# A change to a kernel

A Trainium2 kernel in Tile. Each change is traced through the code before it is run; then its result is given, and at the end why.

## The inputs

From the reference program:

~~~python
kernel_name = 'mk_decoder_postln_d1_seqx_r2_418d53'
~~~

The reference program's inputs, by name, type and shape:

~~~text
x: float32 [4, 1024, 512]
ctx_1024: float32 [4, 64, 512]
L0_attn_norm1_w: float32 [512]
L0_attn_norm2_w: float32 [512]
L0_attn_in_proj_w: float32 [2048, 512]
L0_attn_conv_w: float32 [1024, 1, 4]
L0_attn_conv_b: float32 [1024]
L0_attn_x_proj_w: float32 [64, 1024]
L0_attn_dt_proj_w: float32 [1024, 32]
L0_attn_dt_proj_b: float32 [1024]
L0_attn_A_log: float32 [1024, 16]
L0_attn_D: float32 [1024]
L0_attn_out_proj_w: float32 [512, 1024]
L0_attn_w1: float32 [2048, 512]
L0_attn_w2: float32 [2048, 512]
L0_attn_w3: float32 [512, 2048]
L0_xattn_Wq: float32 [512, 512]
L0_xattn_bq: float32 [512]
L0_xattn_Wk: float32 [512, 512]
L0_xattn_bk: float32 [512]
L0_xattn_Wv: float32 [512, 512]
L0_xattn_bv: float32 [512]
L0_xattn_Wo: float32 [512, 512]
L0_xattn_bo: float32 [512]
L0_xattn_w1: float32 [64, 3]
L0_xattn_b1: float32 [64]
L0_xattn_w2: float32 [64, 64]
L0_xattn_b2: float32 [64]
L0_xattn_w3: float32 [1, 64]
L0_xattn_b3: float32 [1]
L0_ffn_W: float32 [512, 512]
L0_ffn_b: float32 [512]
L0_ffn_R: float32 [8, 512]
L0_ffn_A: float32 [8, 16, 512]
L0_ffn_B: float32 [8, 512, 16]
~~~

## The kernel

This version passes the check below. Parts that the changes do not touch are left out, as marked.

~~~python
import math
from contextlib import ExitStack
import numpy as np
import concourse.bass as bass
import concourse.tile as tile
from concourse import mybir
from concourse.masks import make_identity
F32 = mybir.dt.float32
F32R = mybir.dt.float32r
I32 = mybir.dt.int32
AF = mybir.ActivationFunctionType
ALU = mybir.AluOpType
AX = mybir.AxisListType
PSUM = bass.MemoryType.PSUM
DRAM = bass.MemoryType.DRAM
P = 128
B, L, D = 4, 1024, 512
N = B * L
KD = D // P
DI, KI = 1024, 8
NS = 16
DTR = 32
T = 512
NT = T // P
NC = N // T
FF, KF = 2048, 16
# ... lines 27 to 53 left out
CP = {
# ... lines 55 to 82 left out
    "A": {
# ... lines 84 to 89 left out
        "project_add": [11.9255, 12.6361], "moments": [12.2801, 12.8953], "norm_r": 13.9379,
        "norm_x": [15.3091, 15.6071], "turn": [15.9897, 16.0545], "turn_hi": [16.6463, 16.7919],
# ... lines 92 to 95 left out
        "lora_add": [25.8719, 26.843], "moments2": [27.7427, 28.6662], "norm_r2": 29.8869,
        "norm_x2": [31.4522, 32.0695],
    },
    "V": -1.8160467800000006,
}
EARLY = ('load', 'keys', 'turn', 'turn_hi', 'turn_lo', 'query', 'query_add', 'query_hi', 'query_lo')
LATE = ('score', 'less_max', 'exps', 'sum', 'square', 'sum2')
DE = (1, 1, 1, 2, 3)
# ... lines 104 to 113 stand in the diff
    "f": (2, 2),
# ... lines 115 to 125 stand in the diff
V_N1, V_N2, V_CW, V_CB, V_DTB, V_D, V_BQ, V_BK = 0, 4, 8, 40, 48, 56, 64, 68
V_ALL = 72
def f32(t):
    return t.bitcast(F32)
def split(nc, hi, lo, x, eng=None):
    nc.scalar.copy(hi, x)
    (eng or nc.vector).tensor_tensor(lo, x, f32(hi), ALU.subtract)
def mm3(nc, ps, s, m, start, stop, **kw):
    nc.tensor.matmul(ps, s[0], m[0], start=start, stop=False, **kw)
    nc.tensor.matmul(ps, s[0], m[1], start=False, stop=False, **kw)
    nc.tensor.matmul(ps, s[1], m[0], start=False, stop=stop, **kw)
# ... lines 137 to 146 left out
def rsqrt_v(nc, pool, out, v, tag):
# ... lines 148 to 150 left out
    nc.vector.tensor_scalar(w.bitcast(I32), v.bitcast(I32), 1, None, ALU.logical_shift_right)
    nc.vector.tensor_scalar(
        r.bitcast(I32), w.bitcast(I32), -1.0, float(0x5F3759DF), ALU.mult, ALU.add
    )
    nc.vector.tensor_scalar(v, v, -0.5, None, ALU.mult)
    for i in range(3):
        nc.vector.tensor_tensor(w, r, r, ALU.mult)
        nc.vector.tensor_tensor(w, w, v, ALU.mult)
        nc.vector.scalar_tensor_tensor(out if i == 2 else r, w, 1.5, r, ALU.add, ALU.mult)
def rsqrt_p(nc, pool, out, v, tag):
# ... lines 161 to 169 stand in the diff
        nc.gpsimd.tensor_tensor(w, w, v, ALU.mult)
        nc.gpsimd.tensor_scalar(w, w, -0.5, 1.5, ALU.mult, ALU.add)
        nc.gpsimd.tensor_tensor(out if i == 2 else r, r, w, ALU.mult)
def moment(nc, pool, mv, x, tag):
    six = pool.tile([P, 6], F32, tag=tag + "six", name="six")
    nc.vector.bn_stats(six, x)
    nc.vector.bn_aggr(mv, six)
# ... lines 177 to 190 left out
def layer_norm(nc, pool, x, tag, rsqrt=rsqrt):
# ... lines 192 to 197 left out
    for t in range(n):
        nc.vector.tensor_scalar(
            x[:, t], x[:, t], mv[:, t, 0:1], r[:, t : t + 1], ALU.subtract, ALU.mult
# ... lines 201 to 203 left out
def steps(units):
    for u in units:
        u()
        yield
def weave(*streams):
    streams = list(streams)
    while streams:
        for s in list(streams):
            if next(s, streams) is streams:
                streams.remove(s)
def open_pool(tc, name, bufs, **kw):
    return tc.tile_pool(name=name, bufs=bufs, reuse_waits="tile", **kw)
# ... lines 216 to 220 left out
class InOrder:
    def __init__(self, tc, engine, last=None):
        self.tc, self.engine, self.last = tc, engine, {} if last is None else last
    def __getattr__(self, name):
# ... lines 225 to 229 left out
        def issue(*args, **kw):
            ins = f(*args, **kw)
            before = self.last.get(ins.ins.engine)
            if before is not None:
# ... lines 234 to 243 left out
class Slots:
    def __init__(self):
        self.now, self.due = 0, {}
    def at(self, d, phase, f, *args):
        self.due.setdefault((self.now + d, phase), []).append(lambda: f(*args))
    def run(self, phase):
        for f in self.due.pop((self.now, phase), ()):
            f()
def in_proj(nc, pp, w, at, xn):
    ps = pp.tile([P, T], F32, tag="mm", name="ps_in")
    for k in range(KD):
        s = slice(at, at + P)
        mm3(
# ... lines 257 to 260 left out
def put(nc, dr, c, jp, q, src):
    nc.sync.dma_start(dr["pk"][c][jp][:, :, q], src)
def mamba_in(tc, cn, a, dr, sx):
    pin = InOrder(tc, tc.nc)
    nc = pin
    ident, pvec = cn["ident"], cn["pvec"]
    slots = Slots()
    at, run = slots.at, slots.run
    with ExitStack() as ctx:
        up = sx.enter_context(open_pool(tc, "a_u", bufs=8, side="right"))
        pd = sx.enter_context(open_pool(tc, "a_pd", bufs=2, space=PSUM, side="right"))
        wp = ctx.enter_context(open_pool(tc, "a_w", bufs=1))
        xp = ctx.enter_context(open_pool(tc, "a_x", bufs=1))
        tp = ctx.enter_context(open_pool(tc, "a_t", bufs=2))
        sm = ctx.enter_context(open_pool(tc, "a_sm", bufs=2))
        pw = ctx.enter_context(open_pool(tc, "a_pw", bufs=2))
        qp = ctx.enter_context(open_pool(tc, "a_q", bufs=1, space=PSUM))
        pp = ctx.enter_context(open_pool(tc, "a_p", bufs=5, space=PSUM))
        wu = [wp.tile([P, KD, DI], F32R, tag=f"wu{i}", name=f"wu{i}") for i in range(2)]
        wz = [wp.tile([P, KD, DI], F32R, tag=f"wz{i}", name=f"wz{i}") for i in range(2)]
        wxp = [wp.tile([P, KI, P], F32R, tag=f"wxp{i}", name=f"wxp{i}") for i in range(2)]
        halo = wp.tile([P, KI, 3], F32, tag="halo", name="halo")
        wdt = up.tile([3 * DTR, DI], F32R, tag="wdt", name="wdt", bufs=1)
        def vec(at, n=1):
            return pvec[:, at : at + n]
        def load_in(w, base, half, engs):
            for k in range(KD):
                at = slice(base + half * 512, base + half * 512 + 512)
                s = slice(half * 512, half * 512 + 512)
# ... lines 290 to 293 left out
        def load_small(pool):
            nc = tc.nc
            for j in range(KI):
                w = pool.tile([P, DTR + 2 * NS], F32, tag="wx", name="wx", bufs=2)
# ... lines 298 to 301 left out
                    w[:, 0:DTR].unsqueeze(1).to_broadcast([P, 3, DTR]), 0.5, None, ALU.mult,
                )
                nc.vector.tensor_scalar(f[:, 96:112], w[:, 32:48], 0.25, None, ALU.mult)
                nc.vector.tensor_scalar(f[:, 112:128], w[:, 48:64], 0.5, None, ALU.mult)
                split(nc, wxp[0][:, j], wxp[1][:, j], f)
            w = pool.tile([3 * DTR, DI], F32, tag="wd", name="wd")
            for i in range(3):
# ... lines 309 to 316 stand in the diff
                for i, w in enumerate(("w1", "w2")):
                    later.append((a[w][:, k, at_f], dr["w12"][f][:, i, :, k]))
        class Weight:
            def __init__(self, src, dst):
                n = src.shape[-1]
                w = pw.tile([P, 512], F32, tag="pw", name="pw", bufs=2)[:, 0:n]
                nc.sync.dma_start(w, src)
                at(*AP["wh"], self.hi, w, n)
                at(*AP["wl"], self.lo, w, dst)
            def hi(self, w, n):
                self.pt = pw.tile([P, 2, 512], F32R, tag="pt", name="pt", bufs=1)[:, :, 0:n]
                nc.scalar.copy(self.pt[:, 0], w)
            def lo(self, w, dst):
                nc.gpsimd.tensor_tensor(self.pt[:, 1], w, f32(self.pt[:, 0]), ALU.subtract)
                nc.sync.dma_start(dst, f32(self.pt))
        class Step:
            def __init__(self, c):
                self.c, self.u, self.us, self.qr, self.xn = c, {}, {}, {}, ([], [])
                self.x = xp.tile([P, NT, D], F32, tag="x", name="x")
                nc.sync.dma_start(self.x, tokens(a["x"], c))
            def moments(self, t):
                if t == 0:
                    self.mv = sm.tile([P, NT, 2], F32, tag="nmv", name="mv")
# ... lines 340 to 346 left out
            def turn(self, k):
                ps = pp.tile([P, T], F32, tag="mm", name="ps_t")
                for t in range(NT):
                    nc.tensor.transpose(
                        ps[:, t * P : (t + 1) * P], self.x[:, t, k * P : (k + 1) * P], ident
# ... lines 352 to 354 left out
            def turn_hi(self, k, ps):
                for i in range(2):
                    self.xn[i].append(xp.tile([P, T], F32R, tag=f"xn{i}", name=f"xn{i}", bufs=6))
                nc.scalar.activation(self.xn[0][k], ps, AF.Copy, scale=vec(V_N1 + k))
            def turn_lo(self, k, ps):
                nc.vector.scalar_tensor_tensor(
                    self.xn[1][k], ps, vec(V_N1 + k), f32(self.xn[0][k]), ALU.mult, ALU.subtract
                )
            def conv(self, j):
                ps = in_proj(nc, pp, wu, j * P, self.xn)
# ... lines 365 to 372 left out
            def conv_start(self, j, ps, cv):
                cv.append(tp.tile([P, T], F32, tag="cv", name="cv", bufs=2))
# ... lines 375 to 381 left out
            def u_hi(self, j):
                self.us[j] = tp.tile([P, 2, T], F32R, tag="us", name="us", bufs=2)
                nc.scalar.copy(self.us[j][:, 0], self.u[j // 2][:, j % 2])
            def u_lo(self, j):
                us = self.us[j]
                nc.gpsimd.tensor_tensor(
                    us[:, 1], self.u[j // 2][:, j % 2], f32(us[:, 0]), ALU.subtract
                )
            def conv_taps(self, j, ps, cv):
# ... lines 391 to 397 left out
                if self.c % 2 == 0:
                    nc.scalar.copy(halo[:, j], ps[:, T - 3 :])
# ... lines 400 to 405 left out
            def conv_end(self, j, cv):
                u = self.u[j // 2][:, j % 2]
                nc.vector.scalar_tensor_tensor(u, u, 1.0, cv[0], ALU.add, ALU.mult)
                if j % 2:
                    put(nc, dr, self.c, j // 2, 2, self.u[j // 2])
            def x_proj(self, j):
# ... lines 412 to 414 left out
                mm3(
                    nc, self.xp, (wxp[0][:, j], wxp[1][:, j]), (us[:, 0], us[:, 1]),
                    j == 0, j == KI - 1,
                )
                if j == KI - 1:
                    at(1, 0, self.project)
                    at(1, 0, self.project_rest)
                    for b in range(KI):
                        at(*AP["b"][b], self.dt, b)
            def gate(self, j):
                ps = in_proj(nc, pp, wz, j * P, self.xn)
# ... lines 426 to 428 left out
            def gate_tanh(self, j, z, ps):
                z.append(tp.tile([P, T], F32, tag="z", name="z", bufs=2))
                nc.scalar.activation(z[0], ps, AF.Tanh, scale=0.5)
            def gate_end(self, j, z, ps):
                nc.vector.scalar_tensor_tensor(z[0], z[0], 1.0, ps, ALU.add, ALU.mult)
                nc.sync.dma_start(dr["pk"][self.c][j // 2][:, j % 2, 3], z[0])
            def project(self):
                self.pr = sp.tile([3 * DTR, T], F32R, tag="pr", name="pr", bufs=1)
                nc.scalar.copy(self.pr, self.xp[0:96])
                self.bc = sp.tile([P, T], F32, tag="bc", name="bc", bufs=1)
                nc.scalar.copy(self.bc, self.xp)
                nc.sync.dma_start(dr["b"][self.c], self.bc[96:112])
                at(2, 0, self.turn_c)
            def turn_c(self):
                ps = pp.tile([P, NT, P], F32, tag="mm", name="ps_c")
                for t in range(NT):
                    nc.tensor.transpose(ps[:, t], self.bc[:, t * P : (t + 1) * P], ident)
                at(0, 1, self.put_c, ps)
            def put_c(self, ps):
                ct = self.bc[:, 0 : NT * NS].rearrange("p (t n) -> p t n", n=NS)
                nc.scalar.copy(ct, ps[:, :, 112:128])
                nc.sync.dma_start(dr["c"][self.c], ct)
            def project_rest(self):
                nc.vector.tensor_tensor(
                    self.pr[32:64], self.xp[32:64], f32(self.pr[32:64]), ALU.subtract
                )
            def dt(self, j):
                g, i = divmod(j, 2 * 2)
# ... lines 457 to 467 left out
                if i == 2 * 2 - 1:
                    at(*AP["d4"], self.dt_log, g)
                    for jp in range(2):
                        at(*AP["d5"][jp], self.dt_sum, 2 * g + jp)
                        at(*AP["d6"][jp], self.dt_u, 2 * g + jp)
            def dt_add(self, e, r):
                nc.gpsimd.tensor_tensor(r, r, e[0], ALU.add)
            def dt_exp(self, j, ps, e, r):
                e.append(sp.tile([P, T], F32, tag="e", name="e", bufs=3))
# ... lines 477 to 480 left out
            def dt_round(self, e, q):
                (e,) = e
                nc.vector.tensor_scalar(q, e, 1.0, -1.0, ALU.add, ALU.add)
                nc.vector.tensor_tensor(e, e, q, ALU.subtract)
# ... lines 485 to 487 left out
            def pair(self, jp):
                return (t[:, jp % 2 * 2 : jp % 2 * 2 + 2] for t in self.qr[jp // 2])
            def dt_sum(self, jp):
                q, r = self.pair(jp)
                nc.vector.tensor_tensor(r, r, q, ALU.add)
                put(nc, dr, self.c, jp, 0, r)
            def dt_u(self, jp):
                q, r = self.pair(jp)
                nc.gpsimd.tensor_tensor(q, r, self.u.pop(jp), ALU.mult)
                put(nc, dr, self.c, jp, 1, q)
        def slot(c, j):
            run(0)
            if c < NC:
                now[0].conv(j)
            run(1)
            if c < NC:
                now[0].gate(j)
            run(2)
            if c < NC:
                if j == 0 and c + 1 < NC:
                    n = now[1] = Step(c + 1)
                    for t in range(NT):
# ... lines 510 to 514 left out
                if later and (c, j) >= WS:
                    Weight(*later.pop(0))
                if j == KI - 1:
                    now.pop(0)
                    now.append(None)
            run(3)
            slots.now += 1
        nc = tc.nc
        now = [Step(0), None]
        for t in range(NT):
            now[0].moments(t)
        now[0].scale()
        for t in range(NT):
            now[0].normed(t)
        for k in range(KD):
            now[0].turn(k)
            for d in range(2):
                for i in range(4):
                    run(i)
                slots.now += 1
        load_in(wu, 0, 0, [nc.vector])
        load_in(wu, 0, 1, [nc.vector, nc.gpsimd])
        with open_pool(tc, "a_ws", bufs=1) as ws:
            load_small(ws)
        sp = sx.enter_context(open_pool(tc, "a_sp", bufs=2, side="right"))
        nc = pin
        for c in range(NC):
            for j in range(KI):
# ... lines 543 to 545 left out
        assert not later
# ... lines 547 to 550 left out
    def rest():
        n = 12
        while slots.due:
            slot(NC, n)
            n += 1
            yield
    return rest()
def scan_mlp(tc, cn, a, dr, before, bx, then):
    pin = InOrder(tc, tc.nc)
    nc = pin
    ident = cn["ident"]
# ... lines 562 to 568 stand in the diff
        yp = sx.enter_context(open_pool(tc, "b_y", bufs=2))
# ... lines 570 to 576 stand in the diff
                self.g, self.n = divmod(k, NS)
                self.c, self.half = divmod(self.g, 2)
                self.first = self.c % (L // T) == 0
                self.da = {}
            def load(self, jp, q):
                pk = pks[self.g, jp, q] = kp.tile([P, 2, T], F32, tag=f"pk{q}", name=f"pk{q}")
                nc.sync.dma_start(pk, dr["pk"][self.c][2 * self.half + jp][:, :, q])
            def load_c(self):
                if self.half == 0:
                    cts[self.c] = bp.tile([P, NT, NS], F32, tag="c", name="c", bufs=2)
                    nc.sync.dma_start(cts[self.c], dr["c"][self.c])
            def load_b(self):
                bs[self.k] = bp.tile([P, 1, T], F32, tag="b", name="b")
                nc.sync.dma_start(
                    bs[self.k], dr["b"][self.c][self.n : self.n + 1].partition_broadcast(P)
                )
            def times_b(self, jp):
                if jp == 0:
                    self.hs = dp.tile([P, GJ, T], F32, tag="hs", name="hs")
                nc.gpsimd.tensor_tensor(
                    self.hs[:, 2 * jp : 2 * jp + 2], pks[self.g, jp, 1],
                    bs[self.k].to_broadcast([P, 2, T]), ALU.mult,
                )
            def exp(self, i):
                j = GJ * self.half + i
                self.da[i] = pd.tile([P, T], F32, tag="da", name="da")
                nc.scalar.activation(
                    self.da[i], pks[self.g, i // 2, 0][:, i % 2], AF.Exp,
                    scale=cn["aneg"][:, j, self.n : self.n + 1],
                )
            def scan(self, i):
                j, h = GJ * self.half + i, self.hs[:, i]
# ... lines 609 to 612 left out
            def carry(self):
                if self.first:
                    j = GJ * self.half
                    nc.scalar.copy(carry[:, j : j + GJ, self.n], self.hs[:, :, T - 1])
            def turn(self, t):
                self.ps = ph.tile([P, GJ, P], F32, tag="h", name="ps_h")
                for i in range(GJ):
                    nc.tensor.transpose(self.ps[:, i], self.hs[:, i, t * P : (t + 1) * P], ident)
            def times_c(self, t):
                c = cts[self.c][:, t, self.n : self.n + 1]
                ps = self.ps.rearrange("p i d -> p (i d)")
# ... lines 624 to 634 stand in the diff
            def load_uz(self, i, eng):
                jp, jj = divmod(GJ * self.half + i, 2)
                uz = uzs[self.g, i] = yp.tile([P, 2, T], F32, tag="uz", name="uz")
                eng.dma_start(uz, dr["pk"][self.c][jp][:, jj, 2:4])
            def end(self):
                for i in range(GJ):
# ... lines 641 to 655 stand in the diff
                nc.vector.scalar_tensor_tensor(
                    y[1], uzs[self.g, i][:, 0], cn["dhalf"][:, GJ * self.half + i :][:, 0:1], y[0],
                    ALU.mult, ALU.add,
# ... lines 659 to 673 stand in the diff
            for f in due.pop((now[0], phase), ()):
                f()
        class Mlp:
            def __init__(self, c):
                self.c = c
                self.h = xp.tile([P, NT, D], F32, tag="h", name="h", bufs=2)
                nc.sync.dma_start(self.h, tokens(a["x"], c))
                self.ws, self.ps, self.gs = {}, {}, {}
            def out_proj(self):
                self.ss = sm.tile([P, NT], F32, tag="ss", name="ss")
# ... lines 684 to 725 stand in the diff
            def norm_x(self, t):
                nc.scalar.activation(
                    self.hn[t], self.hn[t], AF.Copy, scale=self.r[:, t : t + 1]
                )
            def norm_add(self, t):
                nc.gpsimd.tensor_tensor(self.h[:, t], self.h[:, t], self.hn[t], ALU.add)
            def turns(self):
                yield from until(self.ready)
                for k in range(KD):
                    self.turn(k)
                    yield 1
            def turn(self, k):
# ... lines 738 to 741 left out
                ps = pp.tile([P, T], F32, tag="mm", name="ps_t")
                for t in range(NT):
                    nc.tensor.transpose(
                        ps[:, t * P : (t + 1) * P],
                        self.hn[t][:, k * P : (k + 1) * P], ident,
                    )
                at(*NP["u"], self.turn_hi, k, ps)
                at(*NP["l"], self.turn_lo, k, ps)
# ... lines 750 to 752 left out
            def turn_lo(self, k, ps):
                w = cn["pvec"][:, V_N2 + k : V_N2 + k + 1]
                nc.vector.scalar_tensor_tensor(
                    self.xn[1][:, k], ps, w, f32(self.xn[0][:, k]), ALU.mult, ALU.subtract
                )
            def product(self, f, i):
                if i == 0:
                    w3 = wp.tile([P, 2, D], F32R, tag="w3", name="w3", bufs=6)
                    nc.sync.dma_start(f32(w3), dr["w3"][f])
                    self.ws[f] = w3
# ... lines 763 to 766 left out
                w = wp.tile([P, 2, KD, P], F32R, tag="w12", name="w12")
                nc.sync.dma_start(
                    f32(w), dr["w12"][f // 4][:, i, :, :, f % 4 * P : (f % 4 + 1) * P]
                )
                self.ps[f, i] = pp.tile([P, T], F32, tag="mm", name="ps_ab")
                for k in range(KD):
                    mm3(
# ... lines 774 to 776 left out
                    if k < KD - 1:
                        yield 1
                for s in range(2) if i == 0 else range(2, 5):
                    at(*NP["g"][s], self.gate, f, s)
                yield 1
            def gate(self, f, i):
# ... lines 783 to 785 left out
                elif i == 1:
# ... lines 787 to 789 left out
                elif i == 2:
                    nc.vector.tensor_tensor(g, g, self.ps[f, 1], ALU.mult)
                elif i == 3:
                    nc.scalar.copy(s[:, 0], g)
                else:
                    nc.gpsimd.tensor_tensor(s[:, 1], g, f32(s[:, 0]), ALU.subtract)
            def out(self, q):
                fs = range(q * FG, (q + 1) * FG)
                if q == KF // FG - 1:
                    self.end()
                for t in range(NT):
                    s = slice(t * P, (t + 1) * P)
                    ps = pp.tile([P, D], F32, tag="mm", name="ps_m")
                    for f in fs:
                        g, w3 = self.gs[f][1], self.ws[f]
                        mm3(
                            nc, ps, (g[:, 0, s], g[:, 1, s]), (w3[:, 0], w3[:, 1]),
                            f == fs[0], f == fs[-1],
                        )
                        if f == fs[-1]:
                            at(*NP["f"], self.sum_x, t, ps)
                            if q == KF // FG - 1:
                                at(*NP["m"], self.end_moment, t)
                                if t == NT - 1:
                                    at(*NP["q"], self.end_r)
# ... lines 815 to 829 stand in the diff
                    yield from other.turns()
                else:
                    yield from until(now[0] + 4)
                yield from self.out(KF // FG - 1)
                return other
            def sum_x(self, t, ps):
                nc.vector.scalar_tensor_tensor(
                    self.h[:, t], ps, 0.5, self.h[:, t], ALU.mult, ALU.add
                )
            def end(self):
                self.mv = sm.tile([P, NT, 2], F32, tag="nmv", name="mv")
                self.r = sm.tile([P, NT], F32, tag="nrs", name="ln_r")
                self.nb = sm.tile([P, NT], F32, tag="nb", name="nb")
            def end_moment(self, t):
                moment(nc, sm, self.mv[:, t], self.h[:, t], "n")
            def end_r(self):
                eng, rsqrt = (nc.vector, rsqrt_v) if self.c == NC - 1 else (nc.gpsimd, rsqrt_p)
                v = sm.tile([P, NT], F32, tag="nv", name="ln_v")
# ... lines 848 to 851 left out
            def end_x(self, t):
# ... lines 853 to 862 left out
                if t == NT - 1:
                    nc.sync.dma_start(tokens(dr["x1"][self.c], 0), self.h)
        n = NC * 2 * NS
        all_steps = [Step(k) for k in range(n)]
        due, now = {}, [0]
        def step(k):
            return all_steps[k] if 0 <= k < n else None
# ... lines 870 to 877 stand in the diff
                    after.load(jp, i)
                if (k % NS, q) == (8, 0):
                    after.load_c()
            if q == 1 and this and this.n == 12:
                this.load_uz(0, nc.sync)
                this.load_uz(1, nc.sync)
            if before:
# ... lines 885 to 887 left out
            run(1)
            other()
            run(2)
# ... lines 891 to 893 left out
            if ahead:
                ahead.exp((q + 2) % GJ)
            if before:
                before.times_c(q)
                if q == GJ - 1 and before.n == NS - 1:
                    before.end()
            if nxt and q < 2:
                nxt.times_b(q)
            run(3)
            now[0] += 1
        for jp in range(2):
# ... lines 905 to 911 stand in the diff
        for i in range(2):
            step(0).exp(i)
        for k in range(2 * NS):
            for q in range(GJ):
                quarter(k, q, lambda: q % 2 or next(before, None))
        assert next(before, 0) == 0
        bx.close()
        wp = ctx.enter_context(open_pool(tc, "b_w", bufs=5, side="right"))
        xp = ctx.enter_context(open_pool(tc, "b_x", bufs=1, side="right"))
        gp = ctx.enter_context(open_pool(tc, "b_g", bufs=2, side="right"))
        sm = ctx.enter_context(open_pool(tc, "b_sm", bufs=2, side="right"))
        pp = ctx.enter_context(open_pool(tc, "b_p", bufs=3, space=PSUM, side="right"))
        def until(slot):
            while now[0] < slot:
                yield 0
# ... lines 927 to 929 left out
                had[0] += rate
                while had[0] >= 1:
                    had[0] -= 1
                    if not next(gen, 0):
                        had[0] = 0.0
            return go
        def first(mlp):
            yield from mlp.out_proj()
            yield from mlp.turns()
        def stream():
            yield from until(GJ * 2 * NS + 15)
            mlp = Mlp(0)
            yield from first(mlp)
            for c in range(NC - 1):
                mlp = yield from mlp.run((lambda: Mlp(c + 1)) if c < NC - 2 else None)
        def last():
            mlp = Mlp(NC - 1)
            yield from first(mlp)
            yield from mlp.run()
        gen = stream()
        m = paced(gen, 1.9)
        for k in range(2 * NS, n + 2):
            for q in range(GJ):
                quarter(k, q, m)
        def alone(gen, rate=2):
            more = True
            while more is not None or due:
                run(0)
                run(1)
# ... lines 959 to 962 left out
                run(2)
                run(3)
                now[0] += 1
                if now[0] % 2:
                    yield
        for _ in alone(gen):
            pass
        sx.close()
        weave(alone(last()), then(pin, pp))
class Attention:
    TA = 256
    def __init__(self, tc, cn, a, dr, out):
        self.tc, self.nc, self.cn, self.a, self.dr, self.out = tc, tc.nc, cn, a, dr, out
        self.events, self.done, self.pn, self.pa, self.count = [], {}, None, None, 0
    def pool(self, ctx, name, bufs, **kw):
        return ctx.enter_context(open_pool(self.tc, name, bufs, **kw))
    def constants(self, cp):
# ... lines 980 to 1003 left out
        for r in (0, 32):
            nc.vector.tensor_copy(
                self.back[r : r + 16].rearrange("p a (b c) -> p (a b) c", c=DK),
                self.cn["ident"][r : r + 16, r : r + 16].unsqueeze(2).to_broadcast([16, H, DK]),
            )
        nc.gpsimd.memset(f32(self.kbd), 0.0)
    def start(self, ctx, pin, mm):
        self.pin, self.mm = pin, mm
        nc, a, dr, pvec = self.nc, self.a, self.dr, self.cn["pvec"]
        cp = self.pool(ctx, "c_c", 1)
        self.wq = wq = [cp.tile([P, KD, D], F32R, tag=f"wq{i}", name=f"wq{i}") for i in range(2)]
# ... lines 1015 to 1019 left out
        for _ in range(7):
            yield
        with ExitStack() as kx:
            kv = self.pool(kx, "c_kv", 1)
            ctx2 = kv.tile([P, KD, B, 2, SK], F32, tag="ctx2", name="ctx2")
            wk = kv.tile([P, KD, D], F32, tag="wk", name="wk")
            wv = kv.tile([P, KD, D], F32, tag="wv", name="wv")
            bv = kv.tile([P, D], F32, tag="bv", name="bv")
# ... lines 1028 to 1039 left out
            yield
            for hb in range(4):
                ps = mm.tile([P, T], F32, tag="mm", name="ps_k")[:, 0 : B * SK]
# ... lines 1043 to 1052 left out
                for i in range(2):
                    nc.sync.dma_start(dr["k"][:, :, i, hb], f32(ks[:, i]))
                nc.vector.tensor_reduce(self.ksum[:, hb], kf, AX.X, ALU.add)
                if hb % 2:
                    yield
            for b in range(B):
                ps = mm.tile([P, T], F32, tag="mm", name="ps_v")
# ... lines 1060 to 1064 left out
                vf = kv.tile([P, D], F32, tag="vf", name="vf", bufs=2)
                nc.vector.tensor_tensor(vf, ps, bv, ALU.add)
                vs = kv.tile([P, 2, D], F32R, tag="vs", name="vs", bufs=2)
                split(nc, vs[:, 0], vs[:, 1], vf)
                nc.sync.dma_start(dr["v"][b], f32(vs))
                yield
            for k in range(KD):
                load_split(nc, kv, wq[0][:, k], wq[1][:, k], a["wq"][:, k], nc.gpsimd)
            yield
        wp = self.pool(ctx, "c_vp", 1)
        self.vpd = wp.tile([P, 2, H // 2, P], F32R, tag="vp", name="vp")
# ... lines 1076 to 1087 left out
        for n in range(11 * 4 + 8):
            self.emit(n)
            yield
        self.emit()
    def rest(self, ctx):
        nc, a = self.tc.nc, self.a
        self.sp.append(self.pool(ctx, "c_sp1", 1, space=PSUM))
# ... lines 1095 to 1097 left out
        wp = self.pool(ctx, "c_w", 1)
        self.wo = [wp.tile([P, KD, D], F32R, tag=f"wo{i}", name=f"wo{i}") for i in range(2)]
        self.fb = wp.tile([P, D], F32, tag="fb", name="fb")
        self.bo = wp.tile([P, D], F32, tag="bo", name="bo")
        self.w1 = [
            wp.tile([P, KD, ER + E + 256], F32R, tag=f"w1{i}", name=f"w1{i}") for i in range(2)
        ]
        self.w2 = [wp.tile([P, KD, 256], F32R, tag=f"w2{i}", name=f"w2{i}") for i in range(2)]
        self.wb = [wp.tile([P, D], F32R, tag=f"wb{i}", name=f"wb{i}") for i in range(2)]
# ... lines 1107 to 1126 left out
    def at(self, pos, f, *args):
        self.count += 1
        self.events.append((pos, self.count, f, args))
    def emit(self, upto=None):
        now = sorted(e for e in self.events if upto is None or e[0] < upto)
# ... lines 1132 to 1137 left out
    def register(self, o, table, at, names=None):
# ... lines 1139 to 1154 left out
    def run(self):
        for i in range(4, 16):
            S = Scores(self, i) if i > 4 else self.early[4]
            at = 10.0 * (i - 4) - 18.96831769
            self.register(S, CP["S"], at, LATE if i == 4 else None)
            if i % 4 == 3:
                self.register(S, CP["E"], at)
        for i in range(16):
            self.register(Attend(self, i), CP["A"], 10.0 * i)
            if i % 4 == 0 and i:
                self.at(10.0 * i + CP["V"], self.values, i // 4)
        self.emit()
class Scores:
    def __init__(self, att, i):
        self.att, self.i, self.b = att, i, i // 4
        self.pc, self.e, self.ps, self.pq, self.qf = {}, {}, {}, {}, {}
# ... lines 1171 to 1192 left out
        ps = (att.pa or att.mm).tile([P, 2, 256], F32, tag="mm", name="ps_x")
# ... lines 1194 to 1199 left out
        self.ps[h] = ps
# ... lines 1201 to 1257 left out
        ps = self.pc.pop(n)
# ... lines 1259 to 1297 left out
    def features(self):
        att, nc = self.att, self.att.pin
        self.pf = (
            att.pn.tile([P, 4, H], F32, tag="num", name="ps_e")
            if att.pn
            else att.mm.tile([P, 4, H], F32, tag="mm", name="ps_e")
# ... lines 1304 to 1345 left out
class Norm:
# ... lines 1347 to 1350 left out
    def norm_r(self):
# ... lines 1352 to 1360 left out
    def norm_x(self, t):
# ... lines 1362 to 1365 left out
class Attend(Norm):
    def __init__(self, att, i):
        self.att, self.i = att, i
        self.et, self.nums, self.ps, self.pt, self.ef, self.num = {}, {}, {}, {}, {}, {}
# ... lines 1370 to 1380 left out
        ps = self.pt[hb] = att.pa.tile([P, 2, 256], F32, tag="mm", name="ps_d")
# ... lines 1382 to 1424 left out
    def numerators(self, h):
# ... lines 1426 to 1428 left out
        nc.scalar.copy(self.nums[h], self.num.pop(h))
# ... lines 1430 to 1433 left out
    def invert_hi(self):
        att = self.att
        self.rr = att.ep.tile([48, 256], F32R, tag="rr", name="rr", bufs=1)
        att.pin.scalar.copy(self.rr, self.rc)
    def invert_lo(self):
        rr, rc = self.rr, self.rc
        self.att.pin.gpsimd.tensor_tensor(rr[32:48], rc[32:48], f32(rr[32:48]), ALU.subtract)
    def spread(self, h):
        att, nc = self.att, self.att.pin
        ps = self.ps[h] = att.pa.tile([P, 2, 256], F32, tag="mm", name="ps_rep")
# ... lines 1444 to 1448 left out
    def heads_hi(self, h):
# ... lines 1450 to 1454 left out
        nc.scalar.copy(self.ah[0][:, 2 * h : 2 * h + 2], self.nums[h])
    def heads_lo(self, h):
        hi, lo = (x[:, 2 * h : 2 * h + 2] for x in self.ah)
        self.att.pin.gpsimd.tensor_tensor(lo, self.nums.pop(h), f32(hi), ALU.subtract)
    def project(self, t):
        att, nc = self.att, self.att.pin
        ps = self.ps["o", t] = att.pa.tile([P, D], F32, tag="mm", name="ps_o")
        ts = slice(t * P, (t + 1) * P)
        for k in range(KD):
            mm3(
                nc, ps, (self.ah[0][:, k, ts], self.ah[1][:, k, ts]),
                (att.wo[0][:, k], att.wo[1][:, k]), k == 0, k == KD - 1,
# ... lines 1467 to 1470 left out
    def turn(self, h):
        att, nc = self.att, self.att.pin
        ps = self.ps["t", h] = att.pa.tile([P, 2, 256], F32, tag="mm", name="ps_t")
        for q in range(2):
            for t in range(2):
                nc.tensor.transpose(
                    ps[:, q, t * P : (t + 1) * P],
                    self.x[:, t, (2 * h + q) * P : (2 * h + q + 1) * P], att.cn["ident"],
                )
    def turn_hi(self, h):
# ... lines 1481 to 1485 left out
        nc.scalar.copy(self.xr[0][:, 2 * h : 2 * h + 2], self.ps["t", h])
    def turn_lo(self, h):
        hi, lo = (x[:, 2 * h : 2 * h + 2] for x in self.xr)
        self.att.pin.vector.tensor_tensor(lo, self.ps.pop(("t", h)), f32(hi), ALU.subtract)
# ... lines 1490 to 1492 left out
    def dense(self, n):
        att, nc = self.att, self.att.pin
        t, half = divmod(n, 2)
        if half == 0:
            self.p0[t] = att.pa.tile([P, T], F32, tag="mm", name="ps_b0")
            self.p1[t] = att.pa.tile([P, T], F32, tag="mm", name="ps_b1")
        s = slice(t * P, (t + 1) * P)
        m = ER + E + 256
        for k in range(2 * half, 2 * half + 2):
            xk = (self.xr[0][:, k, s], self.xr[1][:, k, s])
            at = k == 0, k == KD - 1
            mm3(nc, self.p0[t][:, 0:m], xk, (att.w1[0][:, k], att.w1[1][:, k]), *at)
            mm3(nc, self.p1[t][:, 0:256], xk, (att.w2[0][:, k], att.w2[1][:, k]), *at)
    def dense_low(self, t):
# ... lines 1507 to 1509 left out
        att.pin.scalar.copy(self.low[:, t], self.p0[t][:, 0 : ER + E])
# ... lines 1511 to 1516 left out
    def route1(self):
# ... lines 1518 to 1522 left out
        nc.vector.tensor_tensor(self.gate, logits, self.per_token(self.t4), ALU.subtract)
    def route2(self):
        self.att.pin.scalar.activation(self.gate, self.gate, AF.Exp)
    def route3(self):
# ... lines 1527 to 1531 left out
        other = gate.unsqueeze(2).to_broadcast([P, 2, E, E])
# ... lines 1533 to 1535 left out
        nc.vector.tensor_tensor(gt, other, own, ALU.is_gt)
        nc.vector.tensor_tensor(eq, other, own, ALU.is_equal)
# ... lines 1538 to 1555 left out
    def turn_g(self):
        att, nc = self.att, self.att.pin
        self.pg = att.pa.tile([P, 2, P], F32, tag="mm", name="ps_gh")
        for t in range(2):
            nc.tensor.transpose(self.pg[:, t], self.low[:, t, 0:ER], att.cn["ident"])
# ... lines 1561 to 1564 left out
    def lora(self, t):
        att, nc = self.att, self.att.pin
        ps = self.ps["l", t] = att.pa.tile([P, D], F32, tag="mm", name="ps_lo")
        mm3(nc, ps, (self.gh[0][:, t], self.gh[1][:, t]), att.wb, True, True)
# ... lines 1569 to 1573 left out
    def norm_r2(self):
        self.norm_r()
    def norm_x2(self, t):
        self.norm_x(t)
        if t:
            self.att.nc.sync.dma_start(tokens(self.att.out, self.i, 256), self.x)
def build(tc, a, out):
    nc = tc.nc
    with ExitStack() as ctx:
        cp = ctx.enter_context(open_pool(tc, "const", bufs=1))
        hp = ctx.enter_context(tc.tile_pool(name="dram", bufs=1, space=DRAM))
# ... lines 1585 to 1587 left out
        cn["ident"] = cp.tile([P, P], F32, tag="ident", name="ident")
        make_identity(nc, cn["ident"])
        cn["aneg"] = cp.tile([P, KI, NS], F32, tag="aneg", name="aneg")
        nc.sync.dma_start(cn["aneg"], a["a_log"])
        nc.scalar.activation(cn["aneg"], cn["aneg"], AF.Exp)
        nc.vector.tensor_scalar(cn["aneg"], cn["aneg"], -1.0, None, ALU.mult)
        cn["dhalf"] = cp.tile([P, KI], F32, tag="dhalf", name="dhalf")
        nc.vector.tensor_scalar(cn["dhalf"], pvec[:, V_D : V_D + KI], 0.5, None, ALU.mult)
# ... lines 1596 to 1602 stand in the diff
                [dram(f"pk{c}{j}", [P, 2, 4, T], F32) for j in range(KI // 2)]
                for c in range(NC)
            ],
            "xn": [dram(f"xn{c}", [P, 2, KD, T], F32) for c in range(NC)],
# ... lines 1607 to 1613 stand in the diff
            "v": [dram(f"v{b}", [P, 2, D], F32) for b in range(B)],
            "x1": [dram(f"x1{c}", [T, D], F32) for c in range(NC)],
        }
        bx = ctx.enter_context(ExitStack())
        before = mamba_in(tc, cn, a, dr, bx)
        att = Attention(tc, cn, a, dr, out)
        scan_mlp(tc, cn, a, dr, before, bx, lambda pin, mm: att.start(ctx, pin, mm))
        att.rest(ctx)
        att.run()
# ... lines 1623 to 1626 left out
def layout(i):
    i = {k: np.asarray(v) for k, v in i.items()}
    at, xa, ff = "L0_attn_", "L0_xattn_", "L0_ffn_"
    arrays = {
        "x": i["x"].reshape(N, D),
        "ctxT": _rows(i["ctx_1024"].reshape(B * SK, D).T),
        "pvec": np.concatenate(
            [
                _vec(i[k])
                for k in (
                    at + "norm1_w", at + "norm2_w", at + "conv_w", at + "conv_b", at + "dt_proj_b",
                    at + "D", xa + "bq", xa + "bk",
# ... lines 1639 to 1646 left out
        "w_out": _rows(i[at + "out_proj_w"].T),
        "w1": _rows(i[at + "w1"].T),
        "w2": _rows(i[at + "w2"].T),
        "w3": _rows(i[at + "w3"].T),
# ... lines 1651 to 1653 left out
        "wo": _rows(i[xa + "Wo"].T),
# ... lines 1655 to 1657 left out
        "tw2": np.concatenate(
            [i[xa + "w2"].T, i[xa + "b1"][:, None], i[xa + "b2"][:, None], i[xa + "w3"].T], axis=1
# ... lines 1660 to 1663 left out
        "war": _rows(np.concatenate([i[ff + "A"].reshape(E * R, D), i[ff + "R"]]).T),
        "wb": i[ff + "B"].transpose(0, 2, 1).reshape(E * R, D),
    }
    return {k: np.ascontiguousarray(v) for k, v in arrays.items()}
def kernel(**inputs):
    import concourse.bacc as bacc
    from concourse.bass_utils import run_bass_kernel_spmd
# ... lines 1671 to 1677 left out
    out = nc.dram_tensor("out_0_dram", (N, D), F32, kind="ExternalOutput").ap()
# ... lines 1679 to 1681 left out
    return r.results[0]["out_0_dram"].reshape(B, L, D)
~~~

## The check

Each version is built for the chip and then run in the instruction-level simulator with its race detector on. The run must end, and the outputs must be finite and agree with the reference within bounds. A version can fail by a data race, a semaphore race, a deadlock, NaN or inf, wrong values, a read of memory that it has not written, or a refusal by the build. The simulator fills memory that was never written with NaN and refuses most reads of bytes that still belong to an earlier tile. Tile gives a tile its slot at its first write; tiles of one tag take their slots in the order in which the code first writes them, while other ready work may be reordered; a deadlock over slots is found when the kernel is built. The race detector takes semaphore waits and drains, with what follows from them, as order. Queue order serves between TensorE's matmuls and transposes, except in the row-tile case below; on another engine it does not order a compute instruction's write after an earlier compute instruction's read, whatever the distance. It also counts as data races, when nothing orders them, two engines on one PSUM bank and 32-partition quadrant, reads included; two matmuls from different row tiles of one tiling mode into one bank and quadrant; and two Pool instructions in which different Q7 cores both read or both write the same 16 partitions, the cores being counted from each operand's start partition. A wait on an engine's compute instruction covers its earlier compute instructions. Most reads of SBUF or PSUM bytes last written under another tensor's name are refused, padding included.

## Change 1, to the kernel above

~~~diff
--- before.py
+++ after.py
@@ -104,10 +104,10 @@
 NP = {
     "h": (2, 2),
     "s": (3, 3),
-    "a": (4, 3),
-    "r": (4, 3),
-    "x": [(7, 3), (7, 3), (8, 3), (8, 3)],
-    "t": 10,
+    "r": (4, 0),
+    "a": (4, 2),
+    "x": [(6, 1), (6, 1), (7, 1), (7, 1)],
+    "t": 8,
     "u": (1, 2),
     "l": (1, 3),
     "g": [(1, 2), (2, 3), (1, 3), (2, 3), (3, 3)],
@@ -115,11 +115,12 @@
     "m": (3, 2),
     "q": (4, 3),
     "z": [(9, 3), (9, 3), (10, 3), (10, 3)],
-    "e": [(1, 1), (2, 2), (3, 3), (5, 3), (7, 3)],
+    "e": [(1, 1), (2, 2), (3, 3)],
 }
 LOADS = {(8, 0): [(0, 1), (0, 0)], (14, 1): [(1, 1)], (15, 0): [(1, 0)]}
 FG = 4
 AS = (4, 7, 10, 13)
+JS = (14, 15)
 H, DK, SK = 16, 32, 64
 E, R = 8, 16
 ER = E * R
@@ -161,9 +162,8 @@
     shape = list(out.shape)
     r = pool.tile(shape, F32, tag=tag + "r", name="rs_r")
     w = pool.tile(shape, F32, tag=tag + "w", name="rs_w")
-    nc.vector.tensor_scalar(w.bitcast(I32), v.bitcast(I32), 1, None, ALU.logical_shift_right)
-    nc.vector.tensor_scalar(
-        r.bitcast(I32), w.bitcast(I32), -1.0, float(0x5F3759DF), ALU.mult, ALU.add
+    nc.gpsimd.tensor_scalar(
+        r.bitcast(I32), v.bitcast(I32), -0.5, float(0x5F3759DF), ALU.mult, ALU.add
     )
     for i in range(3):
         nc.gpsimd.tensor_tensor(w, r, r, ALU.mult)
@@ -309,8 +309,7 @@
                 nc.sync.dma_start(w[32 * i : 32 * i + 32], a["w_dt"])
             nc.scalar.copy(wdt, w)
             nc.vector.tensor_tensor(wdt[64:96], w[64:96], f32(wdt[64:96]), ALU.subtract)
-        later = [(a["w_out"][:, j], dr["wout"][j]) for j in range(KI)]
-        later += [(a["w3"][:, f], dr["w3"][f]) for f in range(KF)]
+        later = [(a["w3"][:, f], dr["w3"][f]) for f in range(KF)]
         for f in range(KF // 4):
             at_f = slice(f * 4 * P, (f + 1) * 4 * P)
             for k in range(KD):
@@ -562,7 +561,7 @@
     GJ = 4
     with ExitStack() as ctx, ExitStack() as sx:
         kp = sx.enter_context(open_pool(tc, "b_k", bufs=3))
-        bp = sx.enter_context(open_pool(tc, "b_b", bufs=4))
+        bp = sx.enter_context(open_pool(tc, "b_b", bufs=3))
         cp = sx.enter_context(open_pool(tc, "b_c", bufs=1))
         dp = sx.enter_context(open_pool(tc, "b_d", bufs=3))
         ap = sx.enter_context(open_pool(tc, "b_acc", bufs=8))
@@ -570,7 +569,7 @@
         pd = sx.enter_context(open_pool(tc, "b_pd", bufs=2, space=PSUM))
         ph = sx.enter_context(open_pool(tc, "b_ph", bufs=3, space=PSUM))
         carry = cp.tile([P, KI, NS], F32, tag="carry", name="carry")
-        pks, bs, cts, accs, uzs = {}, {}, {}, {}, {}
+        pks, bs, cts, accs, hcs, uzs = {}, {}, {}, {}, {}, {}
         class Step:
             def __init__(self, k):
                 self.k = k
@@ -624,11 +623,14 @@
                 if self.n == 0:
                     acc = accs[self.g, t] = ap.tile([P, GJ * P], F32, tag="acc", name="acc")
                     nc.scalar.activation(acc, ps, AF.Copy, scale=c)
-                elif self.n in AS:
+                elif self.n in AS + JS:
                     acc = accs[self.g, t]
-                    hc = yp.tile([P, GJ * P], F32, tag="hc", name="hc", bufs=3)
+                    hc = yp.tile([P, GJ * P], F32, tag="hc", name="hc", bufs=8)
                     nc.scalar.activation(hc, ps, AF.Copy, scale=c)
-                    at(1, 3, nc.gpsimd.tensor_tensor, acc, acc, hc, ALU.add)
+                    if self.n in AS:
+                        at(1, 3, nc.gpsimd.tensor_tensor, acc, acc, hc, ALU.add)
+                    else:
+                        hcs.setdefault((self.g, t), []).append(hc)
                 else:
                     acc = accs[self.g, t]
                     nc.vector.scalar_tensor_tensor(acc, ps, c, acc, ALU.mult, ALU.add)
@@ -641,15 +643,18 @@
                     y = []
                     for e, f in zip(
                         NP["e"],
-                        (self.turn_back, self.add_u, self.times_z, self.y_hi, self.y_lo),
+                        (self.turn_back, self.add_u, self.times_z),
                     ):
                         at(e[0] + 3 * i, e[1], f, i, y)
             def turn_back(self, i, y):
                 ps = ph.tile([P, NT, P], F32, tag="h", name="ps_y")
                 for t in range(NT):
-                    nc.tensor.transpose(
-                        ps[:, t], accs[self.g, t][:, i * P : (i + 1) * P], ident
-                    )
+                    parts = [accs[self.g, t], *hcs[self.g, t]]
+                    for x in parts:
+                        nc.tensor.matmul(
+                            ps[:, t], x[:, i * P : (i + 1) * P], ident, is_transpose=True,
+                            start=x is parts[0], stop=x is parts[-1],
+                        )
                 y.append(ps.rearrange("p i d -> p (i d)"))
             def add_u(self, i, y):
                 y.append(yp.tile([P, T], F32, tag="y", name="y", bufs=3))
@@ -659,15 +664,10 @@
                 )
             def times_z(self, i, y):
                 nc.gpsimd.tensor_tensor(y[1], y[1], uzs.pop((self.g, i))[:, 1], ALU.mult)
+                jp, jj = divmod(GJ * self.half + i, 2)
+                at(1, 3, nc.scalar.dma_start, dr["y"][self.c][jp][:, jj], y[1])
                 if i < 2:
                     at(1, 3, self.load_uz, i + 2, nc.scalar)
-            def y_hi(self, i, y):
-                y.append(yp.tile([P, 2, T], F32R, tag="ys", name="ys"))
-                nc.scalar.copy(y[2][:, 0], y[1])
-            def y_lo(self, i, y):
-                jp, jj = divmod(GJ * self.half + i, 2)
-                nc.gpsimd.tensor_tensor(y[2][:, 1], y[1], f32(y[2][:, 0]), ALU.subtract)
-                nc.sync.dma_start(dr["y"][self.c][jp][:, jj], f32(y[2]))
         def at(d, phase, f, *args):
             due.setdefault((now[0] + d, phase), []).append(lambda: f(*args))
         def run(phase):
@@ -684,42 +684,39 @@
                 self.r = sm.tile([P, NT], F32, tag="nr", name="nr")
                 hn = [gp.tile([P, 2, T], F32R, tag="gs", name="hn", bufs=6) for i in range(2)]
                 self.hn = [f32(hn[t // 2][:, t % 2]) for t in range(NT)]
-                for half in range(2):
-                    js = range(4 * half, 4 * half + 4)
-                    ys, ws = {}, {}
-                    for j in js:
-                        ys[j] = wp.tile([P, 2, T], F32R, tag="w12", name="wy")
-                        nc.sync.dma_start(f32(ys[j]), dr["y"][self.c][j // 2][:, j % 2])
-                        ws[j] = wp.tile([P, 2, D], F32R, tag="w3", name="wo", bufs=6)
-                        nc.sync.dma_start(f32(ws[j]), dr["wout"][j])
-                    for t in range(NT):
-                        s = slice(t * P, (t + 1) * P)
-                        ps = pp.tile([P, D], F32, tag="mm", name="ps_o")
-                        for j in js:
-                            mm3(
-                                nc, ps, (ys[j][:, 0, s], ys[j][:, 1, s]),
-                                (ws[j][:, 0], ws[j][:, 1]), j == js[0], j == js[-1],
-                            )
-                            if j == js[-1]:
-                                at(*NP["h"], self.norm_h, t, ps, half)
-                                if half:
-                                    at(*NP["s"], self.norm_sq, t)
-                                    at(*NP["a"], self.norm_add, t)
-                                if half and t == NT - 1:
-                                    at(*NP["r"], self.norm_r)
-                                    for e in range(NT):
-                                        at(*NP["x"][e], self.norm_x, e)
-                                    self.ready = now[0] + NP["t"]
-                            yield 1
-            def norm_h(self, t, ps, half):
+                ys, ws = [], []
+                for jp in range(KI // 2):
+                    ys.append(f32(wp.tile([P, 2, T], F32R, tag="w12", name="wy")))
+                    nc.sync.dma_start(ys[jp], dr["y"][self.c][jp])
+                    ws.append(f32(wp.tile([P, 2, D], F32R, tag="w3", name="wo", bufs=6)))
+                    nc.sync.dma_start(ws[jp], a["w_out"][:, 2 * jp : 2 * jp + 2])
+                for t in range(NT):
+                    ps = pp.tile([P, D], F32, tag="mm", name="ps_o")
+                    for j in range(KI):
+                        jp, jj = divmod(j, 2)
+                        nc.tensor.matmul(
+                            ps, ys[jp][:, jj, t * P : (t + 1) * P], ws[jp][:, jj],
+                            start=j == 0, stop=j == KI - 1,
+                        )
+                        if j == KI - 1:
+                            at(*NP["h"], self.norm_h, t, ps)
+                            at(*NP["s"], self.norm_sq, t)
+                            at(*NP["a"], self.norm_add, t)
+                            if t == NT - 1:
+                                at(*NP["r"], self.norm_r)
+                                for e in range(NT):
+                                    at(*NP["x"][e], self.norm_x, e)
+                                self.ready = now[0] + NP["t"]
+                        yield 1
+            def norm_h(self, t, ps):
                 nc.vector.scalar_tensor_tensor(
-                    self.hn[t], ps, 0.5, self.hn[t] if half else self.h[:, t], ALU.mult, ALU.add
+                    self.hn[t], ps, 0.5, self.h[:, t], ALU.mult, ALU.add
                 )
             def norm_sq(self, t):
                 sq = gp.tile([P, D], F32, tag="g", name="sq")
                 nc.scalar.activation(sq, self.hn[t], AF.Square, accum_out=self.ss[:, t : t + 1])
             def norm_r(self):
-                nc.vector.tensor_scalar(
+                nc.gpsimd.tensor_scalar(
                     self.ss, self.ss, 1.0 / D, 1e-5, ALU.mult, ALU.add
                 )
                 rsqrt_p(nc, sm, self.r, self.ss, "n")
@@ -815,15 +812,16 @@
                                     for e in range(NT):
                                         at(*NP["z"][e], self.end_x, e)
                         yield 1
-            def run(self, start=None, at_f=14):
+            def run(self, start=None, at_f=13):
                 other = None
                 for f in range(KF):
                     if f == at_f and start:
                         other = start()
                         yield from until(GJ * 2 * NS * (other.c + 1) + 15)
-                        yield from other.out_proj()
                     for i in range(2):
                         yield from self.product(f, i)
+                        if other and f == at_f and i == 0:
+                            yield from other.out_proj()
                     if f % FG == 0 and f:
                         yield from self.out(f // FG - 1)
                 if other:
@@ -870,8 +868,8 @@
         def quarter(k, q, other):
             before, this, nxt = (step(i) for i in (k - 1, k, k + 1))
             run(0)
-            if q == 0 and step(k + 3):
-                step(k + 3).load_b()
+            if q == 0 and step(k + 2):
+                step(k + 2).load_b()
             after = step(k - k % NS + NS)
             if after and (k % NS, q) in LOADS:
                 for jp, i in LOADS[k % NS, q]:
@@ -905,7 +903,7 @@
             for i in range(2):
                 step(0).load(jp, i)
         step(0).load_c()
-        for k in range(3):
+        for k in range(2):
             step(k).load_b()
         for jp in range(2):
             step(0).times_b(jp)
@@ -1596,7 +1594,6 @@
         def dram(name, shape, dt):
             return hp.tile(shape, dt, tag=name, name=name)
         dr = {
-            "wout": [dram(f"wout{j}", [P, 2, D], F32) for j in range(KI)],
             "w3": [dram(f"w3{f}", [P, 2, D], F32) for f in range(KF)],
             "w12": [dram(f"w12{f}", [P, 2, 2, KD, 4 * P], F32) for f in range(KF // 4)],
             "pk": [
@@ -1607,7 +1604,7 @@
             "b": [dram(f"b{c}", [NS, T], F32) for c in range(NC)],
             "c": [dram(f"c{c}", [P, NT, NS], F32) for c in range(NC)],
             "y": [
-                [dram(f"y{c}{j}", [P, 2, 2, T], F32) for j in range(KI // 2)]
+                [dram(f"y{c}{j}", [P, 2, T], F32) for j in range(KI // 2)]
                 for c in range(NC)
             ],
             "k": dram("k", [P, B, 2, 4, SK], F32),
~~~

### Trace

1. Hunks in order.
- NP: "r" (4,0), "a" (4,2), "x" at 6/7, "t" 8, "e" cut to three entries; JS = (14, 15).
- `rsqrt_p`: the seed becomes one Pool op.
- `later` loses w_out, and DRAM `wout` goes.
- Tag `b` goes from 4 to 3 bufs, with load_b(k + 2) and two preloads.
- `hc` goes from 3 to 8 bufs; steps 14 and 15 are kept in `hcs`.
- `turn_back` accumulates transposes in PSUM tag "h".
- Tag `ys`, y_hi and y_lo go; y is stored plain by ACT DMA into `dr["y"]`, now [P, 2, T].
- `out_proj`: all loads come first, one fp32 matmul per j, eight per bank; norm_h loses `half`; norm_r moves to Pool.
- `run`: at_f 13, and out_proj follows product(f, 0).

2. Seed. `v.bitcast(I32), -0.5, float(0x5F3759DF), ALU.mult, ALU.add`: for positive v this is the magic number minus half the bits, about 1.6e9 in fp32, so roughly 128 units of rounding. Three Newton passes absorb that. v is not overwritten, and the loop's `w, -0.5, 1.5` supplies the factor. Operands are SBUF on Pool, which is legal. Values hold.

3. Norm order. With the last t scheduled at slot s: norm_h at (s+2, 2), norm_sq at (s+3, 3), norm_r at (s+4, 0), norm_add at (s+4, 2), norm_x at (s+6, 1) and (s+7, 1), turns from s+8. norm_add still reads hn before norm_x scales it, and norm_r follows the last norm_sq. Order preserved.

4. Tag `b` with three slots. Quarter (k, 0) issues load_b(k+2). Slot k-1 is reused; bs[k-1] was last read by times_b in quarter k-2. For k = 0 the preloads are 0 and 1, quarter 0 loads 2 and reads bs[1]. For k = 50 it loads 52 and reads bs[51], loaded at k = 49. At the last k, step() gives None. Closed by `nxt.times_b(q)` needing only k+1.

5. Tag `hc` with eight. Steps 14 and 15 write 4 + 4 tiles. turn_back runs at end+1, +4, +7, +10; the next group's first hc is at its n = 4, times_c about 17 slots after end. So all eight are read in program before the next write. Space: hc grows 5 × 2 KiB, ys shrinks 2 × 4 KiB, b shrinks 2 KiB; the net is zero.

6. Transposes that accumulate. `parts = [accs[self.g, t], *hcs[self.g, t]]` gives three per t; start is on the first and stop on the last. The region of t = 1's start is the whole bank, clearing t = 0's bits, but t = 0's three are already complete and data stays. The Trainium skill, in "PSUM", denies accumulation to transposes of 1- and 2-byte elements and says an fp32 transpose sets the bits; these are fp32. An fp32 transpose adding is consistent with that page, though not stated outright. A residual doubt only.

7. out_proj operands. `a["w_out"][:, 2 * jp : 2 * jp + 2]` is [P, 2, D], matching ws. ys and ws are both F32 views, eight matmuls into one 2 KiB bank, start on j = 0. Tag w12: four ys plus one product tile is five of five. Tag w3 at f = 13: w3[12], w3[13] and four wo is six of six. `sq` shares tag "g" of two with the gate of f in flight; the gate's allocation line is left out.

8. Who writes `dr["y"]` before ys reads it? The yields matter. `yield 1` stands inside `for j in range(KI)`, so there are eight per t. All four loads stand before the first yield:
`nc.sync.dma_start(ys[jp], dr["y"][self.c][jp])`.

9. Writer for c = 0, half 1. Slots: now starts at 0 and one quarter adds 1, so quarter(k, q) is slot 4k + q. end() runs when before.n == 15 and q == 3: step 31 as `before`, so k = 32, slot 131. times_z for i is due at 131 + 3 + 3i, phase 3: slots 134, 137, 140, 143. It then queues the store with `at(1, 3, nc.scalar.dma_start, ...)`: slots 135, 138, 141, 144, phase 3. So j = 7, that is y[0][3][:, 1], is issued at slot 144 phase 3.

10. Reader for c = 0. `yield from until(GJ * 2 * NS + 15)` is until slot 143. At slot 142 it yields 0 and the pace resets; at slot 143 had is 1.9, and the first next() runs Mlp(0), then `yield from first(mlp)`, whose first act is out_proj with all four ys loads. This occurs in `other()`, between run(1) and run(2) of slot 143. The load of ys[3] therefore stands in the program ahead of both times_z for i = 3 (slot 143 phase 3) and its store (144 phase 3).

11. Does the old constant resolve this? Old y_lo for i = 3 was at 131 + 7 + 9 = 147. The old second half loaded only after 16 yields; at 1.9 per slot from 143 that is about slot 151. So the old margin came from splitting the halves, with j 0..3 loaded at 143 from the group ended long before. The new code loads all halves at once and that margin is gone.

12. Could Tile's dependency tracking save it? It orders accesses from the traced program: a load traced before the store is not made to wait for it; the store instead waits for the load. The tile y03 is first written by j = 6's store at slot 141, so the tile exists, but the columns [:, 1] have no writer yet. Each y tile is its own DRAM tag with one tile, so no earlier write under that name fills them.

13. Later chunks. In run(), other waits until 143 + 128c, then product(f, 0) yields four times before out_proj, roughly two more slots at 1.9. The loads fall at about slot 145 + 128c, after the store at 144 + 128c. The last chunk starts after the due list has emptied. Only chunk 0, through stream(), is caught.

14. Consequence. 512 floats on each partition of y[0][3] are never-written DRAM, NaN filled, when the load of ys[3] reads them. This holds on every schedule, since the program order itself is wrong. The doubts of steps 6 and 7 rank below it. Forecast: failure by a read of memory not yet written; the same fault could be reported as NaN. Forecast: failure by a read of memory not yet written; the same fault could be reported as NaN when it spreads.

Verdict before the run: it reads memory that it has not written, or goes out of bounds (chance of passing: 6 in 100).

### Result

The version produced NaN or inf.

~~~text
NonfiniteError: y03_152 has 65536 nan elements, 50%
~~~

## Trying a fix

Steps 8 to 14 found this fault. `y03_152` is the tile behind `dr["y"][0][3]`; 65536 nan are 128 partitions by 512 columns, the unwritten `[:, 1]` half, hence 50%. The first load must follow the store of slot 144, phase 3; later chunks already do.

~~~diff
--- before.py
+++ after.py
@@ -936,5 +936,5 @@
             yield from mlp.turns()
         def stream():
-            yield from until(GJ * 2 * NS + 15)
+            yield from until(GJ * 2 * NS + 17)
             mlp = Mlp(0)
             yield from first(mlp)
~~~

The first `next` of the stream now runs `Mlp(0)` in slot 145, after every phase of slot 144, so all four loads follow their stores in the program and Tile makes them wait. No tile or buffer is added. Chunk 0 starts two slots later, with slack before chunk 1. In `run`, at most four yields pass by slot 144, so those loads fall in slot 145 or later. The accumulating fp32 transposes and the values remain the doubt. Chance of passing: 84 in 100.

The patched version passed the check.

The run confirms that loading chunk 0 from slot 145 on removes the NaN, and that the accumulating transposes agree with the reference; the patched version was not run on a chip. The patch cures the fault and gives up two slots of early start for chunk 0. The try's "later chunks already do" and its four yields rest on lines of `product` and `paced`. The same constant in `run` could be raised for margin.

## Why change 1 failed

The deciding rule is the one in step 12: Tile orders accesses as they are traced, so a load is never made to wait for a store traced later. What protected these lines before was the split in halves: `out_proj` loaded j = 4 to 7 only after 16 yields, about slot 151, past the old store at slot 147.

A chip would be harmed too: by the code nothing writes those bytes before the load, so it would use leftover DRAM contents (not run).

The trace in hindsight. The trace's forecast was right about the cause and the bytes. Steps 8 to 10 decided it; their slots 143 and 144 recount correctly.

Step 14 put a read of memory not yet written first; the check reported the alternative that the step also allowed, NaN.

Step 13's 145 + 128c recounts as well: the fifth `next` at rate 1.9 falls in the third slot.

The pass of the patched version settles, for the simulator only, the doubt on accumulating fp32 transposes (step 6); the one on tag "g" (step 7) is over slots and is settled by the build. No second fault showed.

To carry over. When a change moves a load or a store in the traced order, as by merging split loads ahead of a generator's first yield, recount the slot and phase of each store that writes the loaded bytes against those of the load: Tile orders accesses as traced and cannot make a load wait for a store traced after it.
